# A change to a kernel

A Trainium2 kernel in raw Bass. Each change is traced through the code before it is run; then its result is given, and at the end why.

## The inputs

From the reference program:

~~~python
kernel_name = 'mk_flamingo_gated_d2_seqx_r4_d26c5f'
~~~

The reference program's inputs, by name, type and shape:

~~~text
x: float32 [1, 2048, 256]
ctx_1024: float32 [1, 1601, 256]
mask_BxS2_bk0: bool [1, 1601]
g_xattn: float32 [2]
g_ffn: float32 [2]
L0_xattn_g1: float32 [256]
L0_xattn_b1: float32 [256]
L0_xattn_g2: float32 [256]
L0_xattn_b2: float32 [256]
L0_xattn_Wq: float32 [256, 1024]
L0_xattn_Wkv: float32 [256, 2048]
L0_xattn_Wout: float32 [1024, 256]
L0_ffn_router_w: float32 [256, 8]
L0_ffn_router_b: float32 [8]
L0_ffn_W1: float32 [8, 256, 128]
L0_ffn_b1: float32 [8, 128]
L0_ffn_W2: float32 [8, 128, 256]
L0_ffn_b2: float32 [8, 256]
L1_xattn_Wq: float32 [256, 256]
L1_xattn_bq: float32 [256]
L1_xattn_Wk: float32 [256, 256]
L1_xattn_bk: float32 [256]
L1_xattn_Wv: float32 [256, 256]
L1_xattn_bv: float32 [256]
L1_xattn_Wo: float32 [256, 256]
L1_xattn_bo: float32 [256]
L1_ffn_w_gate: float32 [1024, 256]
L1_ffn_w_up: float32 [1024, 256]
L1_ffn_w_down: float32 [256, 1024]
~~~

## The kernel

This version passes the check below. Parts that the changes do not touch are left out, as marked.

~~~python
import concourse.bass as bass
from concourse import mybir
from contextlib import ExitStack
FP32 = mybir.dt.float32
FP16 = mybir.dt.float16
BF16 = mybir.dt.bfloat16
ALU = mybir.AluOpType
ACT = mybir.ActivationFunctionType
AX = mybir.AxisListType
P = 128
D = 256
DC = D // P
TOK = 2048
NX = TOK // P
CTX = 1601
NCT = -(-CTX // P)
CTXP = NCT * P
CTX_LAST = CTX - (NCT - 1) * P
QB = 512
NU = TOK // QB
HALF = P // 2
# ... lines 22 to 29 left out
FF = 1024
ROUND = 1.5 * 2.0 ** 23
def wait(eng, sem, value):
    if not isinstance(value, int) or value > 0:
        eng.wait_ge(sem, value)
# ... lines 35 to 50 left out
def allocate(nc, ctx):
    m = Memory()
    def sb(name, shape, dt=FP32):
        return ctx.enter_context(nc.sbuf_tensor(name, shape, dt))
# ... lines 55 to 60 left out
    m.tg = sb("tanh_gates", [P, 4])
    m.slot = [ctx.enter_context(nc.psum_tensor(f"slot{n}", [P, 1024], FP32)) for n in range(2)]
    m.bank = [ctx.enter_context(nc.psum_tensor(f"bank{n}", [P, 512], FP32)) for n in range(2)]
    m.wide = ctx.enter_context(nc.psum_tensor("wide", [P, 1024], FP32))
    return m
def stage_setup(nc, m, x_in, gates_in):
    with Semaphores(nc, "setup") as sem, ExitStack() as ctx:
# ... lines 68 to 71 left out
        block = ctx.enter_context(nc.Block())
        @block.sync
        def _(sp):
            sp.dma_start(gates[:, :], gates_in[0:1, :].broadcast_to([P, 4])).then_inc(gates_sem, 16)
            sp.dma_start(m.x[:, :, :], x_in.rearrange("(t p) d -> p t d", p=P)).then_inc(x_in_sem, 16)
            sp.wait_ge(x_in_sem, 16)
        @block.gpsimd
        def _(pool):
            nc.gpsimd.memset(m.ident[:, :], 0.0).then_inc(zeroed, 1)
            pool.wait_ge(zeroed, 1)
            nc.gpsimd.affine_select(out=m.ident[:, :], in_=m.ident[:, :], compare_op=ALU.not_equal, fill=1.0,
                                    base=0, pattern=[[-1, P]], channel_multiplier=1)
        @block.scalar
        def _(act):
            act.wait_ge(gates_sem, 16)
            nc.scalar.activation(m.tg[:, :], gates[:, :], ACT.Tanh)
def stage_norm(nc, m, tag, src, nt, hi=None, lo=None, norms=1, affine=None, load=None, rows=None):
    groups = [list(range(a, min(a + 4, nt))) for a in range(0, nt, 4)] if rows is None else []
    with Semaphores(nc, tag) as sem, ExitStack() as ctx:
        def sb(name, shape, dt=FP32):
            return ctx.enter_context(nc.sbuf_tensor(f"{tag}_{name}", shape, dt))
        stats = sb("stats", [P, nt, 6])
# ... lines 94 to 105 stand in the diff
        n_load = 0
        if load is not None:
            n_load = 1 + (CTX_LAST < P)
        @block.sync
        def _(sp):
            if load is not None:
                full = (nt - 1) * P
                sp.dma_start(src[:, 0:nt - 1, :], load[0:full, :].rearrange("(t p) d -> p t d", p=P)).then_inc(loaded, 16)
                sp.wait_ge(padded, 1)
                sp.dma_start(src[0:CTX_LAST, nt - 1, :], load[full:full + CTX_LAST, :]).then_inc(loaded, 16)
            if affine is not None:
                sp.dma_start(gb[:, :, :], affine).then_inc(gb_loaded, 16)
        @block.vector
        def _(dve):
            nc.vector.memset(eps[:, :], EPS).then_inc(eps_set, 1)
# ... lines 121 to 142 stand in the diff
                    n = g * DC + c
                    dve.wait_ge(hi_done, n + 1)
                    nc.vector.tensor_tensor(lo[:, c, g * 512:g * 512 + w], y[:, n % 2, 0:w],
                                            hi[:, c, g * 512:g * 512 + w], ALU.subtract).then_inc(lo_done, 1)
# ... lines 147 to 155 stand in the diff
                w = len(tiles) * P
                for c in range(DC):
                    n = g * DC + c
                    act.wait_ge(turned, n + 1)
                    if n >= 2:
                        act.wait_ge(lo_done, n - 1)
                    if affine is None:
                        nc.scalar.activation(y[:, n % 2, 0:w], m.slot[n % 2][:, 0:w], ACT.Copy).then_inc(y_ready, 1)
                    else:
                        nc.scalar.activation(y[:, n % 2, 0:w], m.slot[n % 2][:, 0:w], ACT.Identity,
                                             bias=gb[:, 1, c:c + 1], scale=gb[:, 0, c:c + 1]).then_inc(y_ready, 1)
                    act.wait_ge(y_ready, n + 1)
                    nc.scalar.activation(hi[:, c, g * 512:g * 512 + w], y[:, n % 2, 0:w], ACT.Copy).then_inc(hi_done, 1)
# ... lines 169 to 175 stand in the diff
                        pe.wait_ge(y_ready, n - 1)
                    for j, t in enumerate(tiles):
                        last = nc.tensor.transpose(m.slot[n % 2][:, j * P:(j + 1) * P], xn[:, t, c * P:(c + 1) * P],
                                                   m.ident[:, :])
                    last.then_inc(turned, 1)
class Attention:
    def __init__(self, name, latents, head, heads, q_scale, biased, gate):
# ... lines 183 to 188 left out
        self.stacked = head < HALF
        self.q_scale = q_scale
        self.biased = biased
        self.gate = gate
        self.ring = 8 if self.stacked else 5
        self.nl = NX if latents else 0
        self.nt = self.nl + NCT
# ... lines 196 to 205 left out
        self.kparts = [(j * self.nt // n, (j + 1) * self.nt // n) for j in range(n)]
        self.pool_tiles = [t for t in range(self.nt) if t * 20 // 29 != (t + 1) * 20 // 29] if not self.stacked else []
        self.dve_tiles = [t for t in range(self.nt) if t not in self.pool_tiles] if not self.stacked else []
        if self.stacked:
            self.raw_at, self.den_after, self.att_at, self.out_after = 3, 4, 10, 14
# ... lines 211 to 217 stand in the diff
    MS = a.msteps
    G, PITCH, QW, NB, RP = a.heads, a.pitch, a.qblock, a.nblock, a.ring
    PAIRS = G // 2
# ... lines 221 to 223 left out
    with Semaphores(nc, a.name) as sem, ExitStack() as ctx:
        def sb(name, shape, dt=FP32):
            return ctx.enter_context(nc.sbuf_tensor(f"{a.name}_{name}", shape, dt))
# ... lines 227 to 239 left out
        qdiag = sb("q_diag", [P, TOK // QW, G, QW], FP16)
# ... lines 241 to 243 left out
        k_op = [[sb(f"k_op{h}{n}", [P, KEYS], FP16) for n in range(n_pass)] for h in range(G)]
        q_op = [[sb(f"q_op{h}{n}", [P, TOK], FP16) for n in range(n_pass)] for h in range(G)]
# ... lines 246 to 252 left out
        rden = sb("rden", [P, QB])
        att = sb("att", [P, QB])
        gated = sb("gated", [P, 2 * QB])
# ... lines 256 to 258 left out
        mbias = sb("mask_bias", [P, NT])
        if a.biased:
            qk_bias, bscale = sb("qk_bias", [P, 2]), sb("bias_scale", [P, 2])
            bv = sb("bv", [P, a.groups, P])
            bo = sb("bo", [P, D])
# ... lines 264 to 271 stand in the diff
        k_laid = [sem(f"k_laid{c}") for c in range(len(a.kparts))]
        q_laid = [sem(f"q_laid{u}") for u in range(NU)]
# ... lines 274 to 278 left out
        gated_ready, res_added = sem("gated_ready"), sem("res_added")
# ... lines 280 to 282 left out
        block = ctx.enter_context(nc.Block())
# ... lines 284 to 311 left out
        def y_before(it):
            return groups_before(it) if a.biased else it * NKQ
        @block.sync
        def _(sp):
# ... lines 316 to 321 stand in the diff
            sp.wait_ge(zeros_set, 1)
            def lay_q(u, i):
                wait(sp, scores_ready, i * STEPS + (u + 1) * NS if i is not None else 0)
                c = slice(u * QB, (u + 1) * QB)
                for h in range(G):
# ... lines 327 to 334 left out
                    for dst, src in parts:
                        sp.dma_start(dst, src).then_inc(q_laid[u], 16)
            def lay_shift(i, u):
                sp.wait_ge(shift_ready, i * NU + u + 1)
                for h in range(G):
                    dst = q_op[h][-1][HALF:HALF + 1, u * QB:(u + 1) * QB].rearrange("o (j q) -> o j q", q=QW)
                    sp.dma_start(dst, shift[:, h * QW:(h + 1) * QW]).then_inc(shift_laid, 16)
            def lay_k(n, i):
                lo, hi = a.kparts[n]
                wait(sp, scores_ready, i * STEPS + (NU - 1) * NS + hi * PAIRS if i is not None else 0)
                c = slice(lo * P, hi * P)
                for h in range(G):
# ... lines 347 to 354 left out
                    for dst, src in parts:
                        sp.dma_start(dst, src).then_inc(k_laid[n], 16)
            def group(i, last=False):
                if not last:
                    sp.wait_ge(w_split, i + 2)
                    sp.wait_ge(zeros_set, 1)
                    sp.dma_start(w_st[:, :], w_in[i + 2, :, :]).then_inc(w_loaded, 16)
                lay_shift(i, 1)
                sp.wait_ge(out_ready, place(i, 0))
                sp.wait_ge(zeros_set, 1)
                sp.dma_start(wo[:, :], wo_in[i, :, :]).then_inc(wo_loaded, 16)
# ... lines 366 to 379 left out
            sp.wait_ge(w_split, 1)
            sp.dma_start(w_st[:, :], w_in[1, :, :]).then_inc(w_loaded, 16)
# ... lines 382 to 385 left out
                lay_q(u, None)
            lay_shift(0, 0)
# ... lines 388 to 393 stand in the diff
                scale = wscale[:, 0:1].broadcast_to([P, 3 * DC * P])
                pool.wait_ge(w_loaded, n * 16 + 16)
                nc.gpsimd.tensor_tensor(w_hi[:, :], w_st[:, 0:3 * DC * P], scale, ALU.mult)
                if a.biased:
                    nc.gpsimd.tensor_tensor(qk_bias[:, :], w_st[:, 3 * DC * P:], bscale[:, :], ALU.mult)
                nc.gpsimd.tensor_tensor(w16[:, :], w_st[:, 0:3 * DC * P], scale, ALU.mult).then_inc(split16, 1)
                pool.wait_ge(split16, n + 1)
                nc.gpsimd.tensor_tensor(w_lo[:, :], w16[:, :], w_hi[:, :], ALU.subtract).then_inc(w_split, 1)
            def divide(i, u):
                pool.wait_ge(raw_ready, place(i, u))
                pool.wait_ge(inverted, place(i, u))
                nc.gpsimd.tensor_tensor(att[:, :], att[:, :], rden[:, :], ALU.mult).then_inc(att_ready, 1)
            def residual(i, u):
                pool.wait_ge(gated_ready, place(i, u))
                pool.wait_ge(res_added, place(i, u))
                o = (u - 1) % NU
                xs = m.x[:, 4 * o:4 * o + 4, :].rearrange("p t d -> p (t d)")
                nc.gpsimd.tensor_tensor(xs, gated[:, :], xs, ALU.add).then_inc(res_added, 1)
            def add(i, u, t):
# ... lines 413 to 423 left out
                nc.gpsimd.tensor_tensor(acc_p[:, u % 2, :], before, prob[:, k % RP, :], ALU.add).then_inc(added_p, 1)
            def group(i, last=False):
                for u in range(NU):
                    for t in range(NS):
# ... lines 428 to 434 left out
                        if t in a.pool_tiles:
                            add(i, u, t)
            nc.gpsimd.memset(wscale[:, :], WSCALE)
            if a.biased:
                nc.gpsimd.memset(bscale[:, 1:2], 1.0)
                nc.gpsimd.memset(bscale[:, 0:1], a.q_scale)
# ... lines 441 to 448 stand in the diff
            divide(a.groups, 0)
            residual(a.groups, 0)
        @block.scalar
        def _(act):
            def project_values(it):
                g0, y0 = groups_before(it), y_before(it)
                for n, tiles in enumerate(a.vgroups):
                    w = len(tiles) * P
                    act.wait_ge(proj_done, g0 + n + 1)
                    src = bank_of(n)[:, 0:w]
                    if a.biased:
                        act.wait_ge(y_used, y0 + n - RY + 1)
                        nc.scalar.activation(y[:, n % RY, 0:w], src, ACT.Copy, scale=1.0 / WSCALE).then_inc(proj_read, 1)
                    else:
                        dst = val[:, tiles[0]:tiles[-1] + 1, :].rearrange("p t c -> p (t c)")
                        nc.scalar.activation(dst, src, ACT.Copy, scale=1.0 / WSCALE).then_inc(proj_read, 1)
            def project_next(it, n0):
                g0, y0, yn = groups_before(it), y_before(it), n0 if a.biased else 0
                for j in range(NKQ):
                    n, b = n0 + j, (yn + j) % RY
                    w = a.kchunks[j][1] if j < NK else QB
                    act.wait_ge(proj_done, g0 + n + 1)
                    wait(act, y_used, y0 + yn + j - RY + 1)
                    src = bank_of(n)[:, 0:w]
                    scale = (1.0 if j < NK else a.q_scale) / WSCALE
                    if a.biased:
                        bias = qk_bias[:, 1:2] if j < NK else qk_bias[:, 0:1]
                        nc.scalar.activation(y[:, b, 0:w], src, ACT.Identity, bias=bias, scale=scale).then_inc(proj_read, 1)
                    else:
                        nc.scalar.activation(y[:, b, 0:w], src, ACT.Copy, scale=scale).then_inc(proj_read, 1)
            def take_raw(i, u):
                act.wait_ge(av_done, (i * NU + u) * NT + 1)
                nc.scalar.activation(att[:, :], m.bank[(u - 1) % 2][:, :], ACT.Copy).then_inc(raw_ready, 1)
            def gate_outputs(i, u, slot):
                act.wait_ge(out_ready, place(i, u))
                nc.scalar.activation(gated[:, :], m.slot[slot][:, :], ACT.Copy, scale=m.tg[:, a.gate:a.gate + 1]).then_inc(gated_ready, 1)
            def group(i, last=False):
# ... lines 486 to 489 left out
                for u in range(NU):
                    if u == NEXT_AT and not last:
                        project_next(i + 1, NV)
                    for t in range(NS):
# ... lines 494 to 499 left out
                        if k >= RP:
                            o = (k - RP) // PAIRS
                            act.wait_ge(av_done, i * TILES + o + 2)
                            for tiles, added in ((a.pool_tiles, added_p), (a.dve_tiles, added_v)):
                                if o % NT in tiles:
                                    act.wait_ge(added, summed(tiles, i, o // NT, max(tiles.index(o % NT), 1)))
# ... lines 506 to 513 stand in the diff
            take_raw(a.groups, 0)
            gate_outputs(a.groups, 0, 0)
        @block.vector
        def _(dve):
            chain = [0]
            link_sem = sem("dve_chain")
            def link(ins):
                chain[0] += 1
# ... lines 522 to 528 stand in the diff
                nc.vector.memset(ones[:, :], 1.0)
                nc.vector.memset(acc_v[:, 1, :], 1.0)
                nc.vector.memset(acc_p[:, 1, :], 1.0)
# ... lines 532 to 544 stand in the diff
            if a.biased:
                dve.wait_ge(bias_loaded, 32)
# ... lines 547 to 560 stand in the diff
                    w = len(tiles)
                    dve.wait_ge(proj_read, g0 + n + 1)
                    row = bv[:, group:group + 1, :] if isinstance(group, int) else bv[:, bass.ds(group, 1), :]
                    nc.vector.tensor_tensor(val[:, tiles[0]:tiles[-1] + 1, :],
                                            y[:, n % RY, 0:w * P].rearrange("p (t c) -> p t c", c=P),
                                            row.broadcast_to([P, w, P]), ALU.add).then_inc(y_used, 1)
            def project_next(it, n0):
                g0, yn = groups_before(it), n0 if a.biased else 0
                for c in range(len(a.kparts)):
                    wait(dve, k_laid[c], it * 16 * 3 * G)
                for j in range(NKQ):
                    key = j < NK
                    if not key:
                        wait(dve, q_laid[j - NK], it * 16 * 3 * G)
                    c0, w = a.kchunks[j][:2] if key else ((j - NK) * QB, QB)
                    hi, lo = (kn_hi, kn_lo) if key else (qn_hi, qn_lo)
# ... lines 577 to 580 left out
                    nc.vector.tensor_tensor(lo[:, c0:c0 + w], own, hi[:, c0:c0 + w], ALU.subtract).then_inc(y_used, 1)
                    if key and not a.kchunks[j][2]:
                        b0 = c0 - NL * P
                        km = kmask[:, b0:b0 + w]
                        nc.vector.scalar_tensor_tensor(km, hi[:, c0:c0 + w], k0[:, 0:1], valid[:, b0:b0 + w],
                                                       ALU.subtract, ALU.mult).then_inc(kmask_part, 1)
# ... lines 587 to 595 left out
            def max_step(unit, s):
                c, j = s // NB, s % NB
                w = a.mchunks[c][1]
                if s == 0:
                    wait(dve, neg_ready, unit)
                dve.wait_ge(max_ready, unit * MS + s + 1)
                nc.vector.reduce_max(part_max[:, j:j + 1, c], wide[s % 2][:, 0:w], AX.X).then_inc(max_used, 1)
# ... lines 603 to 609 left out
            def add(i, u, t):
# ... lines 611 to 621 left out
                nc.vector.tensor_tensor(acc_v[:, u % 2, :], before, prob[:, k % RP, :], ALU.add).then_inc(added_v, 1)
# ... lines 623 to 629 left out
            def group(i, last=False):
                project_values(i + 1, i)
                for u in range(NU):
# ... lines 633 to 636 left out
                    for t in range(NS):
# ... lines 638 to 644 left out
                        if not a.stacked:
                            if t:
                                add(i, u, t - 1)
                            elif u:
                                add(i, u - 1, NT - 1)
                    if finding:
                        max_of_unit(ahead(i, u))
# ... lines 652 to 657 stand in the diff
                    max_step(u, s)
                max_of_unit(u)
# ... lines 660 to 667 left out
        def _(pe):
            def project_values(it):
                g0 = groups_before(it)
                pe.wait_ge(w_split, it + 1)
                for n, tiles in enumerate(a.vgroups):
                    wait(pe, proj_read, g0 + n - 3 if n >= 4 else 0)
                    for z, t in enumerate(tiles):
                        src = (m.xh, m.xl) if t < NL else (m.ch, m.cl)
# ... lines 676 to 681 left out
            def project_next(it, n0):
                g0 = groups_before(it)
                wait(pe, w_split, 1 if n0 == 0 else 0)
                for j in range(NKQ):
                    n, key = n0 + j, j < NK
                    c0, w, tokens = a.kchunks[j] if key else ((j - NK) * QB, QB, True)
                    src = (m.xh, m.xl) if tokens else (m.ch, m.cl)
                    c1 = c0 if tokens else c0 - NL * P
                    wait(pe, proj_read, g0 + n - 3 if n >= 4 else 0)
                    for q, (wt, half) in enumerate([(w_hi, 0), (w_hi, 1), (w_lo, 0)]):
                        for c in range(DC):
                            ins = nc.tensor.matmul(bank_of(n)[:, 0:w], weights(wt, 1 if key else 0, c), src[half][:, c, c1:c1 + w],
                                                   start=(q == 0 and c == 0), stop=(q == 2 and c == DC - 1))
                    ins.then_inc(proj_done, 1)
            max_before = [None, None]
            def max_step(unit, s, u):
# ... lines 698 to 700 left out
                src = (kmask if masked else kn_hi)[:, first:first + w]
# ... lines 702 to 768 left out
            def group(i, last=False):
# ... lines 770 to 772 left out
                for u in range(NU):
# ... lines 774 to 780 left out
                    for t in range(NS):
# ... lines 782 to 799 left out
                            outputs(i, u, k % 2)
                            k += 1
# ... lines 802 to 809 stand in the diff
                if u:
                    turn(u)
# ... lines 812 to 818 left out
def stage_experts(nc, m, gate, rw_in, rb_in, w1_in, b1_in, w2_in, b2_in):
    NB = TOK // QB
    STEPS = NB * NE
    with Semaphores(nc, "moe") as sem, ExitStack() as ctx:
        def sb(name, shape, dt=FP32):
            return ctx.enter_context(nc.sbuf_tensor(f"moe_{name}", shape, dt))
# ... lines 825 to 840 left out
        routed, exp_done, dvec = sem("routed"), sem("exp_done"), sem("dve_chain")
# ... lines 842 to 847 left out
        block = ctx.enter_context(nc.Block())
# ... lines 849 to 855 left out
        def _(sp):
            sp.wait_ge(zeroed, 1)
            sp.dma_start(rw[:, :, :], rw_in.rearrange("(c p) e -> p c e", p=P)).then_inc(loaded, 16)
            sp.dma_start(b2[0:NE, :], b2_in).then_inc(loaded, 16)
            sp.dma_start(b1[:, :], b1_in).then_inc(loaded, 16)
            sp.dma_start(rb[:, :], rb_in[0:1, :].broadcast_to([P, NE])).then_inc(loaded, 16)
            for c in range(DC):
                sp.dma_start(w1[:, c, :, :], w1_in[:, c * P:(c + 1) * P, :].rearrange("e p f -> p e f")).then_inc(loaded, 16)
            sp.dma_start(w2[:, :, :], w2_in.rearrange("e f d -> f e d")).then_inc(loaded, 16)
        @block.gpsimd
        def _(pool):
            for n, (w, hi, lo, _) in enumerate(splits):
                pool.wait_ge(w_hi_done, 2 * n + 2)
                nc.gpsimd.tensor_tensor(flat(lo), flat(w), flat(hi), ALU.subtract).then_inc(w_ready, 1)
        @block.scalar
        def _(act):
            act.wait_ge(loaded, 16 * 7)
            for n, (w, hi, lo, s) in enumerate(splits):
                nc.scalar.activation(flat(w), flat(w), ACT.Copy, scale=s).then_inc(w_hi_done, 1)
                act.wait_ge(w_hi_done, 2 * n + 1)
                nc.scalar.activation(flat(hi), flat(w), ACT.Copy).then_inc(w_hi_done, 1)
            act.wait_ge(shifted, 1)
            nc.scalar.activation(flat(lg), flat(lg), ACT.Exp).then_inc(exp_done, 1)
            for g in range(NB):
                act.wait_ge(wt_turned, g + 1)
                nc.scalar.activation(wt_h[:, g * QB:(g + 1) * QB], sbank(g), ACT.Copy).then_inc(wt_read, 1)
            for n in range(STEPS):
                e = n % NE
                act.wait_ge(h_ready, n + 1)
                if n >= 2:
                    act.wait_ge(y_done, n - 1)
                nc.scalar.activation(h[:, n % 2, :], hbank(n), ACT.Gelu, bias=b1[:, e:e + 1], scale=1.0 / WSCALE).then_inc(h_done, 1)
                act.wait_ge(y_done, n + 1)
                if n >= 2:
                    act.wait_ge(step_used, n - 1)
                nc.scalar.activation(y_h[:, n % 2, :], y[:, n % 2, :], ACT.Copy).then_inc(yh_done, 1)
        @block.vector
        def _(dve):
            chain = [0]
            def link(ins):
                chain[0] += 1
                ins.then_inc(dvec, 1)
                dve.wait_ge(dvec, chain[0])
# ... lines 899 to 931 left out
            def residual(b):
                dve.wait_ge(step_used, (b + 1) * NE)
                for z in range(2):
                    xs = m.x[:, 4 * b + 2 * z:4 * b + 2 * z + 2, :].rearrange("p t d -> p (t d)")
                    ins = nc.vector.scalar_tensor_tensor(xs, obank(b, z), tgs[:, 0:1], xs, ALU.mult, ALU.add)
# ... lines 937 to 948 left out
        def _(pe):
# ... lines 950 to 1006 left out
            for n in range(STEPS):
                if n + 1 < STEPS:
                    if n >= 1:
# ... lines 1010 to 1043 stand in the diff
            def link(ins):
                chain[0] += 1
# ... lines 1046 to 1052 stand in the diff
            for t in range(NX):
                ins = nc.vector.tensor_reduce(amax[:, t:t + 1], xn[:, t, :], AX.X, ALU.max, apply_absolute_value=True)
            link(ins)
            link(nc.vector.tensor_scalar(amax[:, :], amax[:, :], 1e-5, None, ALU.max))
            link(nc.vector.reciprocal(ascale[:, :], amax[:, :]))
            nc.vector.tensor_scalar(ascale[:, :], ascale[:, :], 127.0, None, ALU.mult)
            link(nc.vector.tensor_scalar(adq[:, :], amax[:, :], 1.0 / 127.0, None, ALU.mult))
            dve.wait_ge(wmean_done, 1)
# ... lines 1061 to 1103 stand in the diff
                act.wait_ge(down_ready, t - 1)
            nc.scalar.activation(ht[:, t % 2, :, :].rearrange("p k q -> p (k q)"), m.wide[:, :], ACT.Copy).then_inc(ht_ready, 1)
        @block.scalar
        def _(act):
            act.wait_ge(scales_ready, 1)
            for t in range(NX):
                act.wait_ge(gate_ready, t + 1)
                if t >= 2:
                    act.wait_ge(h_done, t - 1)
                nc.scalar.activation(sg[:, t % 2, :], m.slot[0][:, :], ACT.Silu, scale=gs[:, t:t + 1]).then_inc(silu_done, 1)
                if t:
                    take_h(t - 1, act)
            take_h(NX - 1, act)
        @block.tensor
        def _(pe):
            pe.wait_ge(wsum_done, 1)
            nc.tensor.matmul(m.bank[0][:, 0:3], ones[:, :], wsum[:, :], start=True, stop=True).then_inc(wmean_done, 1)
            def turn_x(t):
                pe.wait_ge(xi_ready, t + 1)
                pe.wait_ge(scales_ready, 1) if t == 0 else pe.wait_ge(xt_ready, t)
                for c in range(DC):
                    ins = nc.tensor.transpose(m.bank[0][:, c * P:(c + 1) * P], xi[:, t % 2, c * P:(c + 1) * P], m.ident[:, :])
                ins.then_inc(xt_turned, 1)
            def gate_up(t):
                pe.wait_ge(xt_ready, t + 1)
                for n, (slot, used, ready) in enumerate(((m.slot[0], silu_done, gate_ready), (m.slot[1], h_done, up_ready))):
                    if t == 0:
                        pe.wait_ge(wq_done, n + 1)
                    else:
# ... lines 1133 to 1139 stand in the diff
                pe.wait_ge(hi_ready, t + 1)
                if t:
                    pe.wait_ge(ht_ready, t)
                for k in range(KF):
                    ins = nc.tensor.transpose(m.wide[:, k * P:(k + 1) * P], hh[:, t % 2, k * P:(k + 1) * P], m.ident[:, :])
                ins.then_inc(h_turned, 1)
            def down(t):
                pe.wait_ge(ht_ready, t + 1)
                if t == 0:
                    pe.wait_ge(wq_done, 3)
                else:
                    pe.wait_ge(x_done, t)
                for k in range(KF):
# ... lines 1153 to 1163 stand in the diff
    with Semaphores(nc, "context") as sem, ExitStack() as ctx:
        c32 = ctx.enter_context(nc.sbuf_tensor("ctx_t", [P, DC, CTXP], FP32))
# ... lines 1166 to 1168 left out
        block = ctx.enter_context(nc.Block())
        @block.sync
        def _(sp):
            sp.dma_start(c32[:, :, 0:CTX], ctxt_in.rearrange("(c p) t -> p c t", p=P)).then_inc(loaded, 16)
        @block.gpsimd
        def _(pool):
            nc.gpsimd.memset(c32[:, :, CTX:CTXP], 0.0).then_inc(padded, 1)
        @block.vector
        def _(dve):
            dve.wait_ge(loaded, 16)
            dve.wait_ge(padded, 1)
            for c in range(DC):
                nc.vector.tensor_copy(m.ch[:, c, :], c32[:, c, :]).then_inc(hi_done, 1)
            for c in range(DC):
                dve.wait_ge(hi_done, c + 1)
                nc.vector.tensor_tensor(m.cl[:, c, :], c32[:, c, :], m.ch[:, c, :], ALU.subtract)
def stage_store(nc, m, out):
    with Semaphores(nc, "store") as sem, ExitStack() as ctx:
        stored = sem("stored")
        block = ctx.enter_context(nc.Block())
        @block.sync
        def _(sp):
            sp.dma_start(out.rearrange("(t p) d -> p t d", p=P), m.x[:, :, :]).then_inc(stored, 16)
            sp.wait_ge(stored, 16)
def flamingo_kernel(nc, t, out, stages=4):
    with ExitStack() as ctx:
        m = allocate(nc, ctx)
        stage_setup(nc, m, t["x"], t["gates"])
        if stages >= 1:
            with nc.sbuf_tensor("ctx_rows", [P, NCT, D], FP32) as rows:
                stage_norm(nc, m, "nc0", rows, NCT, m.ch, m.cl, affine=t["gb1"], load=t["ctx"])
            stage_norm(nc, m, "nx0", m.x, NX, m.xh, m.xl, norms=2, affine=t["gb2"])
            stage_attention(nc, m, Attention("a0", True, 64, 2, 0.125, False, 0), t["w0"], t["wo0"], (t["mask_row"], t["mask_cols"]))
        if stages >= 2:
            stage_norm(nc, m, "nx1", m.x, NX, m.xh, m.xl)
            stage_experts(nc, m, 2, t["rw"], t["rb"], t["w1"], t["eb1"], t["w2"], t["eb2"])
# ... lines 1205 to 1216 stand in the diff
            L1_xattn_Wq, L1_xattn_bq, L1_xattn_Wk, L1_xattn_bk, L1_xattn_Wv, L1_xattn_bv, L1_xattn_Wo, L1_xattn_bo,
            L1_ffn_w_gate, L1_ffn_w_up, L1_ffn_w_down):
# ... lines 1219 to 1272 left out
~~~

## The check

Each version is built for the chip and then run in the instruction-level simulator with its race detector on. The run must end, and the outputs must be finite and agree with the reference within bounds. A version can fail by a data race, a semaphore race, a deadlock, NaN or inf, wrong values, a read of memory that it has not written, or a refusal by the build. The simulator fills memory that was never written with NaN and refuses most reads of bytes that still belong to an earlier tile.

## Change 1, to the kernel above

~~~diff
--- before.py
+++ after.py
@@ -94,12 +94,14 @@
         mv = sb("mv", [P, nt, 2])
         std = sb("std", [P, nt])
         rstd = sb("rstd", [P, nt])
+        var2 = sb("var2", [P, nt])
         eps = sb("eps", [P, 1])
         xn = sb("xn", [P, nt, D]) if rows is None else rows
         y = sb("y", [P, 2, 512])
         gb = sb("gb", [P, 2, DC])
         loaded, gb_loaded = sem("loaded"), sem("gb_loaded")
         padded, eps_set, stats_done = sem("padded"), sem("eps_set"), sem("stats_done")
+        var2_done = sem("var2_done")
         aggregated, std_done, rstd_done, normed = sem("aggregated"), sem("std_done"), sem("rstd_done"), sem("normed")
         turned, y_ready, hi_done, lo_done = sem("turned"), sem("y_ready"), sem("hi_done"), sem("lo_done")
         block = ctx.enter_context(nc.Block())
@@ -121,22 +123,27 @@
             if load is not None:
                 nc.vector.memset(src[:, nt - 1, :], 0.0).then_inc(padded, 1)
                 dve.wait_ge(loaded, 16 * n_load)
-            for r in range(norms):
-                a = src if r == 0 else xn
-                if r:
-                    dve.wait_ge(normed, nt * r)
-                for t in range(nt):
-                    nc.vector.bn_stats(stats[:, t, :], a[:, t, :]).then_inc(stats_done, 1)
-                for t in range(nt):
-                    dve.wait_ge(stats_done, r * nt + t + 1)
-                    nc.vector.bn_aggr(mv[:, t, :], stats[:, t, :]).then_inc(aggregated, 1)
-                dve.wait_ge(std_done, r + 1)
-                nc.vector.reciprocal(rstd[:, :], std[:, :]).then_inc(rstd_done, 1)
-                dve.wait_ge(rstd_done, r + 1)
-                dve.wait_ge(aggregated, (r + 1) * nt)
-                for t in range(nt):
-                    nc.vector.tensor_scalar(xn[:, t, :], a[:, t, :], mv[:, t, 0:1], rstd[:, t:t + 1],
-                                            ALU.subtract, ALU.mult).then_inc(normed, 1)
+            for t in range(nt):
+                nc.vector.bn_stats(stats[:, t, :], src[:, t, :]).then_inc(stats_done, 1)
+            for t in range(nt):
+                dve.wait_ge(stats_done, t + 1)
+                nc.vector.bn_aggr(mv[:, t, :], stats[:, t, :]).then_inc(aggregated, 1)
+            dve.wait_ge(std_done, 1)
+            nc.vector.reciprocal(rstd[:, :], std[:, :]).then_inc(rstd_done, 1)
+            dve.wait_ge(rstd_done, 1)
+            dve.wait_ge(aggregated, nt)
+            if norms == 2:
+                nc.vector.tensor_tensor(var2[:, :], mv[:, :, 1], rstd[:, :], ALU.mult).then_inc(rstd_done, 1)
+                dve.wait_ge(rstd_done, 2)
+                nc.vector.tensor_tensor(var2[:, :], var2[:, :], rstd[:, :], ALU.mult).then_inc(var2_done, 1)
+                dve.wait_ge(std_done, 2)
+                nc.vector.reciprocal(var2[:, :], std[:, :]).then_inc(rstd_done, 1)
+                dve.wait_ge(rstd_done, 3)
+                nc.vector.tensor_tensor(rstd[:, :], rstd[:, :], var2[:, :], ALU.mult).then_inc(rstd_done, 1)
+                dve.wait_ge(rstd_done, 4)
+            for t in range(nt):
+                nc.vector.tensor_scalar(xn[:, t, :], src[:, t, :], mv[:, t, 0:1], rstd[:, t:t + 1],
+                                        ALU.subtract, ALU.mult).then_inc(normed, 1)
             for g, tiles in enumerate(groups):
                 w = len(tiles) * P
                 for c in range(DC):
@@ -147,9 +154,11 @@
         @block.scalar
         def _(act):
             act.wait_ge(eps_set, 1)
-            for r in range(norms):
-                act.wait_ge(aggregated, (r + 1) * nt)
-                nc.scalar.activation(std[:, :], mv[:, :, 1], ACT.Sqrt, bias=eps[:, 0:1]).then_inc(std_done, 1)
+            act.wait_ge(aggregated, nt)
+            nc.scalar.activation(std[:, :], mv[:, :, 1], ACT.Sqrt, bias=eps[:, 0:1]).then_inc(std_done, 1)
+            if norms == 2:
+                act.wait_ge(var2_done, 1)
+                nc.scalar.activation(std[:, :], var2[:, :], ACT.Sqrt, bias=eps[:, 0:1]).then_inc(std_done, 1)
             if affine is not None:
                 act.wait_ge(gb_loaded, 16)
             for g, tiles in enumerate(groups):
@@ -169,7 +178,7 @@
         @block.tensor
         def _(pe):
             for g, tiles in enumerate(groups):
-                pe.wait_ge(normed, (norms - 1) * nt + tiles[-1] + 1)
+                pe.wait_ge(normed, tiles[-1] + 1)
                 for c in range(DC):
                     n = g * DC + c
                     if n >= 2:
@@ -211,7 +220,7 @@
         else:
             self.raw_at, self.den_after, self.att_at, self.out_after = 2, 4, 10, 13
         self.turn_after, self.res_at = 7, self.out_after + 2
-def stage_attention(nc, m, a, w_in, wo_in, mask_in, bv_in=None, bo_in=None):
+def stage_attention(nc, m, a, w_in, wo_in, mask_in, bv_in=None, bo_in=None, ahead_of_use=()):
     NT, NL, KEYS = a.nt, a.nl, a.keys
     NK, NV = len(a.kchunks), len(a.vgroups)
     NKQ = NK + NU
@@ -264,8 +273,9 @@
             bos = sb("bo_gated", [P, D])
         w_loaded, w_split, wo_loaded = sem("w_loaded"), sem("w_split"), sem("wo_loaded")
         split16, wscale_set = sem("w_scaled"), sem("wscale_set")
+        fetched = sem("fetched")
         mask_loaded, bias_loaded = sem("mask_loaded"), sem("bias_loaded")
-        zeros_set, prep = sem("zeros_set"), sem("prep")
+        zeros_set, diag_zeroed, prep = sem("zeros_set"), sem("diag_zeroed"), sem("prep")
         proj_done, proj_read = sem("proj_done"), sem("proj_read")
         y_used, hi_ready = sem("y_used"), sem("hi_ready")
         next_ready, kmask_part = sem("next_ready"), sem("kmask_part")
@@ -316,6 +326,8 @@
             sp.dma_start(w_st[:, :], w_in[0, :, :]).then_inc(w_loaded, 16)
             sp.dma_start(valid_u8[:, :], mask_in[0][0:1, :].broadcast_to([P, CTXP])).then_inc(mask_loaded, 16)
             sp.dma_start(mcol_u8[:, :], mask_in[1]).then_inc(mask_loaded, 16)
+            for dst, src in ahead_of_use:
+                sp.dma_start(dst, src).then_inc(fetched, 16)
             if a.biased:
                 sp.dma_start(bv[:, :, :].rearrange("p n c -> p (n c)"), bv_in[0:1, :].broadcast_to([P, a.groups * P])).then_inc(bias_loaded, 16)
                 sp.dma_start(bo[:, :], bo_in[0:1, :].broadcast_to([P, D])).then_inc(bias_loaded, 16)
@@ -388,6 +400,7 @@
             with sp.Fori(0, a.groups - 1) as i:
                 group(i)
             group(a.groups - 1, last=True)
+            wait(sp, fetched, 16 * len(ahead_of_use))
         @block.gpsimd
         def _(pool):
             def split(n):
@@ -441,8 +454,19 @@
             nc.gpsimd.memset(w16[:, 0:1], 0.0).then_inc(wscale_set, 1)
             pool.wait_ge(wscale_set, 1)
             split(0)
+            nc.gpsimd.memset(qdiag[:, :, :, :], 0.0).then_inc(diag_zeroed, 1)
+            for h in range(G):
+                lo = 0 if a.stacked else HALF
+                nc.gpsimd.memset(k_op[h][-1][lo:P, :], 1.0)
+                ins = nc.gpsimd.memset(q_op[h][-1][lo:P, :], 0.0)
+            ins.then_inc(zeros_set, 1)
             pool.wait_ge(proj_read, NKQ)
             split(1)
+            pool.wait_ge(prep, 1)
+            if a.biased:
+                for t in range(NX):
+                    nc.gpsimd.tensor_tensor(m.x[:, t, :], m.x[:, t, :], bos[:, :], ALU.add)
+            nc.gpsimd.memset(gated[:, 0:1], 0.0).then_inc(res_added, 1)
             with pool.Fori(0, a.groups - 1) as i:
                 group(i)
             group(a.groups - 1, last=True)
@@ -506,8 +530,9 @@
                         slot = slots.index(("scores", u, t))
                         nc.scalar.activation(prob[:, k % RP, :], m.slot[slot % 2][:, :], ACT.Exp,
                                              bias=mbias[:, t // PAIRS:t // PAIRS + 1]).then_inc(probs_ready, 1)
+            act.wait_ge(w_split, 1)
+            project_next(0, 0)
             act.wait_ge(prep, 1)
-            project_next(0, 0)
             with act.Fori(0, a.groups - 1) as i:
                 group(i)
             group(a.groups - 1, last=True)
@@ -522,7 +547,6 @@
                 ins.then_inc(link_sem, 1)
                 dve.wait_ge(link_sem, chain[0])
             nc.vector.memset(mbias[:, :], 0.0)
-            nc.vector.memset(qdiag[:, :, :, :], 0.0)
             nc.vector.memset(wo[:, :], 0.0)
             nc.vector.memset(m.bank[1][:, :], 1.0)
             if not a.stacked:
@@ -532,13 +556,6 @@
             if a.stacked:
                 row = m.ident[:, :].rearrange("p (g c) -> p g c", c=PITCH)[:, :, PITCH // 2:PITCH // 2 + 1]
                 nc.vector.tensor_copy(spread[:, :].rearrange("p (g c) -> p g c", c=PITCH), row.broadcast_to([P, G, PITCH]))
-            for h in range(G):
-                for op, v in ((k_op, 1.0), (q_op, 0.0)):
-                    t = op[h][-1]
-                    lo = 0 if a.stacked else HALF
-                    link(nc.vector.memset(t[lo:P, :], 0.0))
-                    link(nc.vector.memset(t[HALF:HALF + 1, :], v))
-            nc.vector.memset(rden[:, :], 0.0).then_inc(zeros_set, 1)
             dve.wait_ge(mask_loaded, 32)
             nc.vector.tensor_copy(valid[:, :], valid_u8[:, :])
             link(nc.vector.tensor_scalar(mbias[:, NL:NT], mcol_u8[:, :], -1.0, -MASKED, ALU.add, ALU.mult))
@@ -547,14 +564,10 @@
                 ones_cols = bv[:, :, :].rearrange("p n (h c) -> p (n h) c", c=PITCH)[:, :, PITCH // 2:]
                 link(nc.vector.memset(ones_cols, 1.0))
                 link(nc.vector.tensor_scalar(bos[:, :], bo[:, :], m.tg[:, a.gate:a.gate + 1], None, ALU.mult))
-                for t in range(NX):
-                    ins = nc.vector.tensor_tensor(m.x[:, t, :], m.x[:, t, :], bos[:, :], ALU.add)
-                link(ins)
             nc.vector.memset(rden[:, 0:1], 0.0).then_inc(prep, 1)
             nc.vector.memset(rden[:, 1:2], 0.0).then_inc(av_done, 1)
             nc.vector.memset(rden[:, 2:3], 0.0).then_inc(added_p, 1)
             nc.vector.memset(rden[:, 3:4], 0.0).then_inc(added_v, 1)
-            nc.vector.memset(rden[:, 4:5], 0.0).then_inc(res_added, 1)
             def project_values(it, group):
                 g0 = groups_before(it)
                 for n, tiles in enumerate(a.vgroups if a.biased else []):
@@ -652,6 +665,7 @@
                 if not a.stacked:
                     add(i, NU - 1, NT - 1)
             k0 = kn_hi[:, NL * P:NL * P + 1]
+            dve.wait_ge(diag_zeroed, 1)
             project_next(0, 0)
             for u in range(AHEAD):
                 for s in range(MS):
@@ -802,8 +816,8 @@
                         if t == a.turn_after and (not last or u < AHEAD + 1):
                             turn(ahead(i, u))
                 values(i, NU - 1, NT - 1, groups)
+            project_next(0, 0)
             pe.wait_ge(prep, 1)
-            project_next(0, 0)
             pe.wait_ge(next_ready, 1)
             for u in range(AHEAD):
                 max_before[:] = [None, None]
@@ -1010,34 +1024,30 @@
                         first(n + 1)
                     spread(n + 1)
                 second(n)
-def stage_quantised(nc, m, xn, gate, wg_in, wu_in, wd_in):
+def stage_quantised(nc, m, xn, gate, wf):
     KF = FF // P
     with Semaphores(nc, "ffn") as sem, ExitStack() as ctx:
         def sb(name, shape, dt=FP32):
             return ctx.enter_context(nc.sbuf_tensor(f"ffn_{name}", shape, dt))
-        wf = [sb(f"w{n}", [P, 2048]) for n in range(3)]
         wq = [sb(f"wq{n}", [P, 2048], BF16) for n in range(3)]
         ones = sb("ones", [P, P])
         wsum, wmean, wscale = sb("wsum", [P, 3]), sb("wmean", [P, 3]), sb("wscale", [P, 3])
         amax, ascale, adq = sb("amax", [P, NX]), sb("ascale", [P, NX]), sb("adq", [P, NX])
+        gain = sb("gain", [P, 1])
         gs, us = sb("gate_scale", [P, NX]), sb("up_scale", [P, NX])
         xi = sb("xi", [P, 2, D])
-        xt = sb("xt", [P, 2, DC, P], BF16)
+        xt = sb("xt", [P, 3, DC, P], BF16)
         sg = sb("silu", [P, 2, FF])
         hh = sb("h", [P, 2, FF])
         hmax, hscale, hdq = sb("hmax", [P, 2]), sb("hscale", [P, 2]), sb("hdq", [P, 2])
         ht = sb("ht", [P, 2, KF, P], BF16)
-        w_loaded, dvec, wsum_done, wmean_done, wq_done = sem("w_loaded"), sem("dve_chain"), sem("wsum_done"), sem("wmean_done"), sem("wq_done")
+        dvec, wsum_done, wmean_done, wq_done = sem("dve_chain"), sem("wsum_done"), sem("wmean_done"), sem("wq_done")
+        xi_part = sem("xi_part")
         xi_ready, xt_turned, xt_ready = sem("xi_ready"), sem("xt_turned"), sem("xt_ready")
         gate_ready, up_ready, silu_done, h_done = sem("gate_ready"), sem("up_ready"), sem("silu_done"), sem("h_done")
         hi_ready, h_turned, ht_ready, down_ready, x_done = sem("hi_ready"), sem("h_turned"), sem("ht_ready"), sem("down_ready"), sem("x_done")
         scales_ready = sem("scales_ready")
         block = ctx.enter_context(nc.Block())
-        @block.sync
-        def _(sp):
-            for n, w in enumerate((wg_in, wu_in)):
-                sp.dma_start(wf[n][:, :].rearrange("p (c f) -> p c f", c=DC), w.rearrange("(c p) f -> p c f", p=P)).then_inc(w_loaded, 16)
-            sp.dma_start(wf[2][:, :].rearrange("p (k d) -> p k d", k=KF), wd_in.rearrange("(k p) d -> p k d", p=P)).then_inc(w_loaded, 16)
         @block.vector
         def _(dve):
             chain = [0]
@@ -1046,7 +1056,6 @@
                 ins.then_inc(dvec, 1)
                 dve.wait_ge(dvec, chain[0])
             nc.vector.memset(ones[:, :], 1.0)
-            dve.wait_ge(w_loaded, 48)
             for n in range(3):
                 ins = nc.vector.tensor_reduce(wsum[:, n:n + 1], wf[n][:, :], AX.X, ALU.add, apply_absolute_value=True)
             ins.then_inc(wsum_done, 1)
@@ -1061,43 +1070,47 @@
             link(nc.vector.tensor_scalar(wmean[:, :], m.bank[0][:, 0:3], 1.0 / (FF * D), 1e-5, ALU.mult, ALU.max))
             link(nc.vector.reciprocal(wscale[:, :], wmean[:, :]))
             nc.vector.tensor_scalar(gs[:, :], adq[:, :], wmean[:, 0:1], None, ALU.mult)
+            nc.vector.tensor_scalar(gain[:, :], wmean[:, 2:3], m.tg[:, gate:gate + 1], None, ALU.mult)
             nc.vector.tensor_scalar(us[:, :], adq[:, :], wmean[:, 1:2], None, ALU.mult).then_inc(scales_ready, 1)
             for n in range(3):
                 link(nc.vector.tensor_scalar(wf[n][:, :], wf[n][:, :], wscale[:, n:n + 1], ROUND, ALU.mult, ALU.add))
                 link(nc.vector.tensor_scalar(wf[n][:, :], wf[n][:, :], ROUND, 1.0, ALU.subtract, ALU.min))
                 nc.vector.tensor_scalar(wq[n][:, :], wf[n][:, :], -1.0, None, ALU.max).then_inc(wq_done, 1)
-            def quantise_x(t):
-                link(nc.vector.tensor_scalar(xi[:, t % 2, :], xn[:, t, :], ascale[:, t:t + 1], ROUND, ALU.mult, ALU.add))
-                nc.vector.tensor_scalar(xi[:, t % 2, :], xi[:, t % 2, :], ROUND, 127.0, ALU.subtract, ALU.min).then_inc(xi_ready, 1)
             def take_x(t):
                 dve.wait_ge(xt_turned, t + 1)
-                nc.vector.tensor_scalar(xt[:, t % 2, :, :].rearrange("p c q -> p (c q)"), m.bank[0][:, 0:D], -128.0, None, ALU.max).then_inc(xt_ready, 1)
+                nc.vector.tensor_scalar(xt[:, t % 3, :, :].rearrange("p c q -> p (c q)"), m.bank[0][:, 0:D], -128.0, None, ALU.max).then_inc(xt_ready, 1)
             def residual(t):
                 dve.wait_ge(down_ready, t + 1)
                 nc.vector.scalar_tensor_tensor(m.x[:, t, :], m.bank[1][:, 0:D], hdq[:, t % 2:t % 2 + 1], m.x[:, t, :], ALU.mult, ALU.add).then_inc(x_done, 1)
-            quantise_x(0)
             take_x(0)
+            take_x(1)
             for t in range(NX):
-                if t + 1 < NX:
-                    quantise_x(t + 1)
-                    take_x(t + 1)
                 dve.wait_ge(up_ready, t + 1)
                 dve.wait_ge(silu_done, t + 1)
                 nc.vector.scalar_tensor_tensor(hh[:, t % 2, :], m.slot[1][:, :], us[:, t:t + 1], sg[:, t % 2, :],
                                                ALU.mult, ALU.mult).then_inc(h_done, 1)
                 dve.wait_ge(h_done, t + 1)
+                mx = hmax[:, t % 2:t % 2 + 1]
+                link(nc.vector.tensor_reduce(mx, hh[:, t % 2, :], AX.X, ALU.max, apply_absolute_value=True))
                 if t:
                     residual(t - 1)
-                mx = hmax[:, t % 2:t % 2 + 1]
-                link(nc.vector.tensor_reduce(mx, hh[:, t % 2, :], AX.X, ALU.max, apply_absolute_value=True))
-                link(nc.vector.tensor_scalar(mx, mx, 1e-5, None, ALU.max))
+                link(nc.vector.tensor_scalar(mx, mx, 1e-5, 1.0 / 127.0, ALU.max, ALU.mult))
                 link(nc.vector.reciprocal(hscale[:, t % 2:t % 2 + 1], mx))
-                link(nc.vector.tensor_scalar(hscale[:, t % 2:t % 2 + 1], hscale[:, t % 2:t % 2 + 1], 127.0, None, ALU.mult))
-                link(nc.vector.tensor_scalar(hdq[:, t % 2:t % 2 + 1], mx, 1.0 / 127.0, wmean[:, 2:3], ALU.mult, ALU.mult))
-                link(nc.vector.tensor_scalar(hdq[:, t % 2:t % 2 + 1], hdq[:, t % 2:t % 2 + 1], m.tg[:, gate:gate + 1], None, ALU.mult))
                 link(nc.vector.tensor_scalar(hh[:, t % 2, :], hh[:, t % 2, :], hscale[:, t % 2:t % 2 + 1], ROUND, ALU.mult, ALU.add))
                 nc.vector.tensor_scalar(hh[:, t % 2, :], hh[:, t % 2, :], ROUND, 127.0, ALU.subtract, ALU.min).then_inc(hi_ready, 1)
+                link(nc.vector.tensor_scalar(hdq[:, t % 2:t % 2 + 1], mx, gain[:, :], None, ALU.mult))
+                if t + 2 < NX:
+                    take_x(t + 2)
             residual(NX - 1)
+        @block.gpsimd
+        def _(pool):
+            pool.wait_ge(scales_ready, 1)
+            for t in range(NX):
+                if t >= 2:
+                    pool.wait_ge(xt_turned, t - 1)
+                nc.gpsimd.tensor_scalar(xi[:, t % 2, :], xn[:, t, :], ascale[:, t:t + 1], ROUND, ALU.mult, ALU.add).then_inc(xi_part, 1)
+                pool.wait_ge(xi_part, t + 1)
+                nc.gpsimd.tensor_scalar(xi[:, t % 2, :], xi[:, t % 2, :], ROUND, 127.0, ALU.subtract, ALU.min).then_inc(xi_ready, 1)
         def take_h(t, act):
             act.wait_ge(h_turned, t + 1)
             if t >= 2:
@@ -1133,7 +1146,7 @@
                         pe.wait_ge(used, t)
                     for z in range(2):
                         for c in range(DC):
-                            ins = nc.tensor.matmul(slot[:, z * 512:(z + 1) * 512], xt[:, t % 2, c, :],
+                            ins = nc.tensor.matmul(slot[:, z * 512:(z + 1) * 512], xt[:, t % 3, c, :],
                                                    wq[n][:, c * FF + z * 512:c * FF + (z + 1) * 512], start=(c == 0), stop=(c == DC - 1))
                     ins.then_inc(ready, 1)
             def turn_h(t):
@@ -1153,11 +1166,13 @@
                     ins = nc.tensor.matmul(m.bank[1][:, 0:D], ht[:, t % 2, k, :], wq[2][:, k * D:(k + 1) * D], start=(k == 0), stop=(k == KF - 1))
                 ins.then_inc(down_ready, 1)
             turn_x(0)
+            turn_x(1)
             gate_up(0)
             for t in range(NX):
                 if t + 1 < NX:
-                    turn_x(t + 1)
                     gate_up(t + 1)
+                if t + 2 < NX:
+                    turn_x(t + 2)
                 turn_h(t)
                 down(t)
 def stage_context(nc, m, ctxt_in):
@@ -1205,12 +1220,16 @@
         if stages >= 3:
             stage_norm(nc, m, "nx2", m.x, NX, m.xh, m.xl)
             stage_context(nc, m, t["ctxt"])
+            wf = [ctx.enter_context(nc.sbuf_tensor(f"ffn_w{n}", [P, FF * DC], FP32)) for n in range(3)]
+            chunks = (DC, DC, FF // P)
+            fetch = [(w[:, :].rearrange("p (c f) -> p c f", c=c), src.rearrange("(c p) f -> p c f", p=P))
+                     for w, c, src in zip(wf, chunks, (t["wg"], t["wu"], t["wd"]))]
             stage_attention(nc, m, Attention("a1", False, 16, 4, 0.25, True, 1), t["w1a"], t["wo1"], (t["all_row"], t["all_cols"]),
-                            t["bv"], t["bo"])
+                            t["bv"], t["bo"], fetch)
         if stages >= 4:
             with nc.sbuf_tensor("xn_rows", [P, NX, D], FP32) as rows:
                 stage_norm(nc, m, "nx3", m.x, NX, rows=rows)
-                stage_quantised(nc, m, rows, 3, t["wg"], t["wu"], t["wd"])
+                stage_quantised(nc, m, rows, 3, wf)
         stage_store(nc, m, out)
 def lay_out(x, ctx_1024, mask_BxS2_bk0, g_xattn, g_ffn, L0_xattn_g1, L0_xattn_b1, L0_xattn_g2, L0_xattn_b2, L0_xattn_Wq,
             L0_xattn_Wkv, L0_xattn_Wout, L0_ffn_router_w, L0_ffn_router_b, L0_ffn_W1, L0_ffn_b1, L0_ffn_W2, L0_ffn_b2,
~~~

### Trace

**Step 1, the hunks in order.**
- stage_norm: adds `var2` [P, nt] and `var2_done`. The two-pass loop becomes one pass plus a closed form for `norms == 2`, and the PE wait on `normed` loses its offset.
- stage_attention: `ahead_of_use` DMAs on `fetched`, with a final sync wait.
- `qdiag`, `k_op` and `q_op` memsets move from Vector to GpSimd, with `diag_zeroed` and `zeros_set`. The full `rden` memset goes.
- The `m.x += bos` adds and the first `res_added` move to GpSimd (`gated[:, 0:1]`).
- ACT and PE run `project_next(0, 0)` before their `prep` wait. Vector waits on `diag_zeroed` first.
- stage_quantised: `wf` comes from the caller, x quantising moves to GpSimd, `xt` gets 3 slots, `gain` is new, and the scale arithmetic is regrouped.
- Caller: `wf` is allocated before attention a1, and three fetches are passed in.

**Step 2, norm arithmetic.** After the first norm the mean is 0 and the variance is v·r², with r = 1/sqrt(v+eps). The code forms v·r, then ·r, then a second Sqrt with the same eps. The final factor is r·1/sqrt(v·r²+eps), which matches two norms. `rstd` is [P, nt] and `mv[:, :, 1]` is [P, nt], so shapes agree.

**Step 3, norm ordering.** Does the second Sqrt overwrite `std` during the first reciprocal? ACT waits `var2_done` 1, issued after Vector waited `rstd_done` 1 and 2. Does `reciprocal(var2)` overwrite ACT's input? Vector waits `std_done` 2 first. `rstd_done` steps 1, 2, 3, 4, each increment waited before the next. `xn` is written only after count 4. For nx0, nt = 16: PE group 0 waits `normed` 4 and group 3 waits 16, which are the true counts. With norms = 1, `aggregated` reaches nt before any read of `mv`.

**Step 4, who still relies on `zeros_set`.** Sync uses it before laying operands and before `sp.dma_start(wo[:, :], ...)`. The operand memsets are on GpSimd and the increment is on the last of them. Each Q7 core takes its share in order and an instruction completes only when all cores have, so the earlier memsets are covered. `wo` is still zeroed by Vector, no longer under `zeros_set`. Is that a race? The DMA also waits `out_ready, place(i, 0)`. Since `residual` waits `res_added` at place(0,0) against one initial increment, that place is 1. `out_ready` 1 needs PE past `pe.wait_ge(prep, 1)`, and `prep` is set by a later Vector instruction than the `wo` memset. Ordered.

**Step 5, operand contents.** Previously `k_op[-1]` had 0 below its data and 1 in row 64; now it holds 1 from `lo`. `q_op[-1]` is 0 there, and only row 64 later receives the shift. Spare rows give 1·0 = 0. Stacked, lo = 0, data rows are overwritten by `lay_k` and `lay_q`; both count 3·G DMAs, though the row lists are left out. Scores are unchanged if the lists match.

**Step 6, `qdiag`.** Its only initial write is the GpSimd memset. Vector waits `diag_zeroed` before `project_next(0, 0)`, and PE waits `next_ready` before the max steps. The filling lines are left out.

**Step 7, early projection.** PE waits `w_split` 1 inside `project_next` because n0 == 0. ACT waits it too, covering `qk_bias`, which GpSimd wrote before `w_split`. Could PE write `m.bank[1]` during Vector's memset to 1.0? `bank_of` is left out. In a group the same four-bank ring runs at `NEXT_AT`, while `m.bank[(u - 1) % 2]` still awaits `take_raw`, so use of the slots is more likely. Not settled by a printed line.

**Step 8, startup cycle check.** GpSimd: split(0), memsets, then `proj_read` NKQ. ACT gives those from PE's `proj_done`, with `y_used` from Vector. Vector needs masks, biases and `diag_zeroed`, all earlier than GpSimd's wait. Then `prep` is already set. No cycle.

**Step 9, residual and `gated`.** GpSimd adds `bos` after `prep`, then increments `res_added` from the `gated` memset. `residual` waits 1 before reading `m.x`. ACT's first write of `gated` waits `out_ready`; `divide` comes after the memset in GpSimd order, and outputs consume its `att_ready`. The PE wait itself is unprinted. Ordered through that chain.

**Step 10, `rden` and `mbias`.** Full `rden` initialisation is gone; only columns 0 to 3 get zeros. The first `divide` waits `inverted`, whose writer is left out, but its name and the all-row denominators suggest a full write. The removed links also stood between the `mbias` memset and the `mbias[:, NL:NT]` write. Both are Vector, with at least four instructions and the mask wait between. It is write after write, not a read; the Vector page's stale case is a read after write. A small risk remains.

**Step 11, fetch and space.** 2048 columns: c = 2, f = 1024 and c = 8, f = 256 both fit. Sync waits `fetched` 48 at the end; for a0 the value is 0 and the wait is skipped. `wf` adds 24 KiB during a1. Its keys are 1664 against a0's 3712, so a1 should sit well under a0's footprint; the exact total cannot be formed.

**Step 12, x tiles on GpSimd.** It waits `scales_ready`, set after `ascale` was written and links passed. xi slot reuse: t = 2 waits `xt_turned` 1, t = 15 waits 14, so the turn of t-2 is done. The second operation waits `xi_part` t+1. PE `turn_x(1)` waits `xt_ready` 1, so bank 0 is free.

**Step 13, `xt` slots.** At trip t Vector's `take_x(t + 2)` writes slot (t+2)%3 = (t-1)%3. The reader gate_up(t-1) is finished because Vector waited `up_ready` t+1. t = 0 writes slot 2, fresh. t = 13 writes tile 15 into slot 0, last held by tile 12, with `up_ready` 14 met.

**Step 14, FFN cycle.** Trip t on PE: gate_up(t+1) needs `xt_ready` t+2, which take_x(t+1) gave on trip t-1 (for t = 0, before the loop), plus `h_done` t+1, given before Vector's other waits. turn_x(t+2) then needs `xt_ready` t+2 and xi. Vector's residual(t-1) needs down(t-1), issued before gate_up(t+1). ACT's take_h(t-1) follows silu t, whose gate_up(t) was issued before turn_h(t-1). At t = 15 both `if`s are skipped. It progresses.

**Step 15, FFN scales.** mx = max(·, 1e-5)/127, reciprocal = 127/max, and `hdq` = mx·wmean2·tanh gate, as before. `hdq` is linked before residual(t) on the next trip. hh slot reuse at t+2 follows residual(t), whose `down_ready` implies turn_h(t) ended.

**Step 16, weighing.** No printed line shows a fault. The riskiest new access is the `wo` DMA no longer covered by `zeros_set`, closed by `sp.wait_ge(out_ready, place(i, 0))` with PE's `prep` wait. Residual doubts are `bank_of`, the writer of `rden`, and the unlinked `mbias` overwrite; a race would be the likeliest failure. A pass is the forecast.

Verdict before the run: it passes the check (chance of passing: 77 in 100).

### Result

The version failed with a data race.

~~~text
RaceCondition: Single-core race (core 0)
WRITE(a0_mask_bias) without proper synchronization with prior op WRITE(a0_mask_bias) which is DVE instruction #113, but this WRITE is only synchronized with DVE instructions through #112.
Prior Instruction I-3195 : DVE Memset out=[dt.float32@a0_mask_bias_set:[[29, 128], [1, 29]]] mode=Const constant=0 
Current Instruction I-3203 : DVE TensorScalarPtr out=[dt.float32@a0_mask_bias_set+16:[[29, 128], [1, 13]]] in=[dt.uint8@a0_mcol_u8_set:[[13, 128], [1, 13]], -1, 1000000000000000000000000000000] op0=AluOpType.add reverse0=False op1=AluOpType.mult reverse1=False apply_transpose=False is_tensor_scalar_addr=False is_scalar_tensor_tensor=False is_tensor_tensor_scan=False negate_second_output=False  update:S[a0_dve_chain]++1
Prior Instruction Traceback:
  File
~~~

## Trying a fix

Step 10 found it: I-3195, Vector instruction #113, is the `mbias` memset over 29 columns; I-3203 rewrites 13 from column 16, synchronised only through #112. The removed operand links ordered them. The memset's completion must be covered by a wait or an explicit drain before that write, and `link` supplies such a wait. The traceback is cut.

~~~diff
--- before.py
+++ after.py
@@ -547,5 +547,5 @@
                 ins.then_inc(link_sem, 1)
                 dve.wait_ge(link_sem, chain[0])
-            nc.vector.memset(mbias[:, :], 0.0)
+            link(nc.vector.memset(mbias[:, :], 0.0))
             nc.vector.memset(wo[:, :], 0.0)
             nc.vector.memset(m.bank[1][:, :], 1.0)
~~~

The link makes Vector wait for the memset before any later write of `mbias`, in both attention stages. The chain semaphore gains one increment outside any loop, matched by Python's own count, and depends on no other engine, so it adds no deadlock. What can still fail is what the first fault hid: `bank_of` against the memset of `m.bank[1]`, or the writer of `rden`. A pass is likelier. Chance of passing: 77 in 100.

The patched version failed with a data race.

~~~text
RaceCondition: Serialization hazard (Pool instruction with Q7 core 4 writing SBUF partitions 64-79 then Pool instruction with Q7 core 0 writing SBUF partitions 64-79): the earlier instruction is Pool instruction #14 and engine Pool is only synchronized with Pool instructions through #12 when the current instruction issues; two Q7 cores both reading, or both writing, the same 16 SBUF partitions at the same time can corrupt data and hang the Pool engine (seen on trn2 hardware). Make the Pool engine wait for the earlier instruction's completion before it issues the current one.
Earlier instruction:
I-711 :  PL Memset out=[dt.float16@a0_q_diag_set:[[4096, 128], [1, 4096]]] mode=Const constant=0  update:S[a0_diag_zeroed]++1
Current instruction:
I-712 :  PL Memset out=[dt.float16@a0_k_op01_set+237568:[[3712, 64], [1, 3712]]] mode=Const constant=15360 
~~~

### A second try, on top of the first

The run stops on another instruction pair and no longer names `mbias`; a fault that the first one hid shows. I-711, Pool #14, is the `qdiag` memset over 128 partitions, with partitions 64-79 on core 4. I-712 is a `k_op` memset of value 1.0 starting at partition 64, so core 0 takes 64-79. Pool is synchronised only through #12. Change 1 moved these memsets to Pool without a wait: only Vector waits `diag_zeroed`. The same slip follows the operand loop. `split(1)` starts at partition 0 after memsets from `HALF`, and the wait on `proj_read` counts ACT work that does not depend on `zeros_set`. Pool must wait at both changes of start partition. Between the operand memsets the start stays equal, so no wait is needed there.

~~~diff
--- before.py
+++ after.py
@@ -456,4 +456,5 @@
             split(0)
             nc.gpsimd.memset(qdiag[:, :, :, :], 0.0).then_inc(diag_zeroed, 1)
+            pool.wait_ge(diag_zeroed, 1)
             for h in range(G):
                 lo = 0 if a.stacked else HALF
@@ -461,4 +462,5 @@
                 ins = nc.gpsimd.memset(q_op[h][-1][lo:P, :], 0.0)
             ins.then_inc(zeros_set, 1)
+            pool.wait_ge(zeros_set, 1)
             pool.wait_ge(proj_read, NKQ)
             split(1)
~~~

The first wait covers `qdiag` and the earlier `w_lo` write before the start moves to partition 64; the second covers the operand memsets before it returns to 0. Each semaphore gets its single increment from Pool just before, so neither wait can deadlock, and no buffer is added. The other printed Pool operands start at partition 0. A hidden fault around `m.bank[1]`, `rden` or the FFN stage remains the risk, and a pass is likelier. Chance of passing: 79 in 100.

The patched version passed the check.

The run confirms the three waits together for the check; the patched version was not run on a chip. It cures both faults, the `mbias` order only for the check. The second try is wrong that "the same slip follows the operand loop". `split(1)` begins with `pool.wait_ge(w_loaded, n * 16 + 16)`, which is 32. The DMA of `w_in[1, :, :]` that brings that count is issued by Sync after its `sp.wait_ge(zeros_set, 1)`, so the operand memsets were already complete. Only the wait on `diag_zeroed` was missing in a0; the Pool wait on `zeros_set` is redundant. In a1 `lo` is 0, so the start never changes and neither added Pool wait is needed. The move to GpSimd stays.

## Why change 1 failed

For the race detector, Vector program order alone does not order two overlapping writes; that rule comes from the first message. Before the change, a0 had 2 heads × 2 operands × 2 = 8 `link(nc.vector.memset(...))` calls between them, each waiting for a Vector instruction issued after the `mbias` memset.

The second message gives another rule: where two Pool instructions put different Q7 cores on the same 16 partitions, both reading or both writing, Pool must wait for the earlier one's completion. The cores are counted from the operand's start partition. This hazard is real on trn2. Before the change these memsets ran on Vector, which has no such cores.

For the `mbias` pair a chip is probably unharmed. The Trainium skill's VectorE page measures stale same-engine reads with no operation between, and says one intervening Vector operation removes them. Here at least `wo`, `m.bank[1]` and the `valid` copy intervene. The page's measurement is of read after write, not write after write, so this is likely, not run.

On a chip. Only the checker objects to this; by the code and the pages no harm to the result on a chip follows (not run).

The trace in hindsight. Step 10 reached the exact pair and dismissed it: "at least four instructions and the mask wait between. It is write after write, not a read". It let distance and hazard kind replace a completion wait, and used a chip measurement to answer what the race detector would accept. The diff deleted two `link(...)` lines per operand; looking for the next wait on Vector's own completion shows none before the `mbias[:, NL:NT]` write.

Step 4 checked who waits on `zeros_set` and took completion by all cores as enough. It did not ask which core serves which partitions once the start moves from 0 to `HALF`. Step 16 then ranked `wo` as the riskiest, and its "No printed line shows a fault" was false: the lines of both pairs are printed.

The footprint comparison in step 11 is also unsupported. `k_op` and `q_op` are allocated per head, 2 heads in a0 and 4 in a1, and `wf` adds 24 KiB in a1, so "well under a0's footprint" does not follow from the key counts. The patched version builds with the same `wf`, so space was no failure. The doubts on `bank_of` and `rden` concern lines the patched version keeps, and the check reported nothing there.

To carry over. When a block carrying self-waits is moved off an engine, list each `link` removed and, for every overlapping pair of accesses it stood between, writes included, name the remaining wait that follows from the earlier access's completion, either directly or through another engine. For this race detector, intervening instructions are not such a wait. A DMA wait is one only if the DMA was itself issued after that completion: the wait on `mask_loaded` is not, the wait on `w_loaded` in `split(1)` is. When the block lands on GpSimd, compare the start partitions of Pool instructions that have no completion wait between them, and where a changed start gives the same partitions to another core, both instructions reading or both writing them, put a completion wait or an explicit drain unless a chain of waits already gives that order.
